# Shortening the tail of the second expert pass: the last expert's low-half cut, per-tile accumulate and store, and an earlier load of the fallback verdict

A Trainium2 kernel in raw Bass, reviewed for correctness before it was run.

## The reference

~~~python
import numpy as np
import jax
import jax.numpy as jnp
def _softmax(x, axis=-1):
    return jax.nn.softmax(x, axis=axis)
def _gelu(x):
    return jax.nn.gelu(x, approximate=True)
def _silu(x):
    return jax.nn.silu(x)
def _sigmoid(x):
    return jax.nn.sigmoid(x)
def _layernorm(x, axis=-1, eps=1e-05):
    m = jnp.mean(x, axis=axis, keepdims=True)
    v = jnp.var(x, axis=axis, keepdims=True)
    return (x - m) / jnp.sqrt(v + eps)
def _scatter_add(tgt, idx, src, axis=0):
    return tgt.at[idx].add(src)
def _segment_sum(src, seg, n):
    return jax.ops.segment_sum(src, seg, n)
kernel_name = 'mk_hybrid_d1_jaxref_r8_02353d'
def setup_inputs(seed: int=0):
    np.random.seed(seed)
    _w = jnp.asarray
    def _L0_attn_a_setup():
        import jax, jax.numpy as jnp
        import numpy as np
        B, L, D_MODEL, D_STATE = (8, 512, 128, 64)
        key = jax.random.key(seed)
        k1, k2, k3, k4 = jax.random.split(key, 4)
        u = jax.random.normal(k1, (B, L, D_MODEL), dtype=jnp.float32)
        A_log = jnp.log(jnp.arange(1, D_STATE + 1, dtype=jnp.float32))
        D = jax.random.normal(k2, (D_MODEL,), dtype=jnp.float32)
        C_re = jax.random.normal(k3, (D_MODEL, D_STATE), dtype=jnp.float32)
        C_im = jax.random.normal(k4, (D_MODEL, D_STATE), dtype=jnp.float32)
        log_dt = jnp.log(jnp.full((D_MODEL,), 0.01, dtype=jnp.float32))
        return {'u': u, 'A_log': A_log, 'D': D, 'C_re': C_re, 'C_im': C_im, 'log_dt': log_dt}
    _L0_attn_a_in = _L0_attn_a_setup()
    def _L0_attn_b_setup():
        import math
        import jax, jax.numpy as jnp
        import numpy as np
        N_EMBD = 128
        N_HEAD = 16
        N_QUERY_SETS = 4
        B, T = (8, 128)
        key = jax.random.key(seed)
        kx, kw1, kw2 = jax.random.split(key, 3)
        C = N_EMBD
        x = jax.random.normal(kx, (B, T, C), dtype=jnp.float32)
        W_attn = jax.random.normal(kw1, ((N_QUERY_SETS + 2) * C, C), dtype=jnp.float32) * (1.0 / math.sqrt(C))
        W_proj = jax.random.normal(kw2, (C, N_QUERY_SETS * C), dtype=jnp.float32) * (1.0 / math.sqrt(N_QUERY_SETS * C))
        return {'x': x, 'W_attn': W_attn, 'W_proj': W_proj}
    _L0_attn_b_in = _L0_attn_b_setup()
    def _L0_ffn_setup():
        import jax, jax.numpy as jnp
        import numpy as np
        D_MODEL = 128
        NUM_EXPERTS = 8
        TOP_K = 2
        B, S = (4, 256)
        key = jax.random.key(seed)
        ks = jax.random.split(key, 7)
        scale_in = 1.0 / np.sqrt(D_MODEL)
        scale_hid = 1.0 / np.sqrt(2 * D_MODEL)
        return {'x': jax.random.normal(ks[0], (B, S, D_MODEL), dtype=jnp.float32), 'Wg': jax.random.normal(ks[1], (D_MODEL, NUM_EXPERTS), dtype=jnp.float32) * scale_in, 'bg': jnp.zeros((NUM_EXPERTS,), dtype=jnp.float32), 'W1': jax.random.normal(ks[2], (NUM_EXPERTS, D_MODEL, 2 * D_MODEL), dtype=jnp.float32) * scale_in, 'b1': jnp.zeros((NUM_EXPERTS, 2 * D_MODEL), dtype=jnp.float32), 'W2': jax.random.normal(ks[3], (NUM_EXPERTS, 2 * D_MODEL, D_MODEL), dtype=jnp.float32) * scale_hid, 'b2': jnp.zeros((NUM_EXPERTS, D_MODEL), dtype=jnp.float32)}
    _L0_ffn_in = _L0_ffn_setup()
    _d = {'L0_attn_a_u': _L0_attn_a_in['u'], 'L0_attn_a_A_log': _L0_attn_a_in['A_log'], 'L0_attn_a_D': _L0_attn_a_in['D'], 'L0_attn_a_C_re': _L0_attn_a_in['C_re'], 'L0_attn_a_C_im': _L0_attn_a_in['C_im'], 'L0_attn_a_log_dt': _L0_attn_a_in['log_dt'], 'L0_attn_b_W_attn': _L0_attn_b_in['W_attn'], 'L0_attn_b_W_proj': _L0_attn_b_in['W_proj'], 'L0_ffn_Wg': _L0_ffn_in['Wg'], 'L0_ffn_bg': _L0_ffn_in['bg'], 'L0_ffn_W1': _L0_ffn_in['W1'], 'L0_ffn_b1': _L0_ffn_in['b1'], 'L0_ffn_W2': _L0_ffn_in['W2'], 'L0_ffn_b2': _L0_ffn_in['b2']}
    _x0 = _d['L0_attn_a_u']
    _d['L0_attn_a_u'] = jax.random.normal(jax.random.fold_in(jax.random.key(seed), 1), (16, 256, 128), dtype=_x0.dtype)
    del _x0
    return _d
def reference(L0_attn_a_u, L0_attn_a_A_log, L0_attn_a_D, L0_attn_a_C_re, L0_attn_a_C_im, L0_attn_a_log_dt, L0_attn_b_W_attn, L0_attn_b_W_proj, L0_ffn_Wg, L0_ffn_bg, L0_ffn_W1, L0_ffn_b1, L0_ffn_W2, L0_ffn_b2):
    def _L0_attn_a_ref(u, A_log, D, C_re, C_im, log_dt):
        import jax, jax.numpy as jnp
        import numpy as np
        B, L, D_MODEL, D_STATE = (8, 512, 128, 64)
        L_ = u.shape[1]
        dt = jnp.exp(log_dt)
        A = -jnp.exp(A_log)
        t = jnp.arange(L_, dtype=u.dtype)
        at = dt[:, None, None] * A[None, None, :] * t[None, :, None]
        K = jnp.einsum('mn,mln->ml', C_re, jnp.exp(at))
        u_f = jnp.fft.rfft(u.transpose(0, 2, 1), n=2 * L_)
        k_f = jnp.fft.rfft(K, n=2 * L_)
        y = jnp.fft.irfft(u_f * k_f, n=2 * L_)[..., :L_]
        return y.transpose(0, 2, 1) + u * D
    def _L0_attn_b_ref(x, W_attn, W_proj):
        import math
        import jax, jax.numpy as jnp
        import numpy as np
        N_EMBD = 128
        N_HEAD = 16
        N_QUERY_SETS = 4
        B, T = (8, 128)
        Bz, Tz, C = x.shape
        hd = C // N_HEAD
        scale = 1.0 / math.sqrt(hd)
        qkv = x @ W_attn.T
        parts = jnp.split(qkv, N_QUERY_SETS + 2, axis=-1)
        k = parts[-2].reshape(Bz, Tz, N_HEAD, hd).transpose(0, 2, 1, 3)
        v = parts[-1].reshape(Bz, Tz, N_HEAD, hd).transpose(0, 2, 1, 3)
        causal = jnp.tril(jnp.ones((Tz, Tz), dtype=bool))
        outs = []
        for g in range(N_QUERY_SETS):
            q = parts[g].reshape(Bz, Tz, N_HEAD, hd).transpose(0, 2, 1, 3)
            att = jnp.einsum('bhqd,bhkd->bhqk', q, k) * scale
            att = jnp.where(causal, att, -jnp.inf)
            att = jax.nn.softmax(att, axis=-1)
            y = jnp.einsum('bhqk,bhkd->bhqd', att, v)
            outs.append(y.transpose(0, 2, 1, 3).reshape(Bz, Tz, C))
        combined = jnp.concatenate(outs, axis=-1)
        return combined @ W_proj.T
    def _L0_ffn_ref(x, Wg, bg, W1, b1, W2, b2):
        import jax, jax.numpy as jnp
        import numpy as np
        D_MODEL = 128
        NUM_EXPERTS = 8
        TOP_K = 2
        B, S = (4, 256)
        Bb, Ss, D = x.shape
        E = Wg.shape[1]
        xf = x.reshape(-1, D)
        logits = xf @ Wg + bg
        probs = jax.nn.softmax(logits, axis=-1)
        w, idx = jax.lax.top_k(probs, TOP_K)
        w = w / jnp.sum(w, axis=-1, keepdims=True)
        comb = jnp.sum(jax.nn.one_hot(idx, E, dtype=xf.dtype) * w[..., None], axis=1)
        h = jax.nn.relu(jnp.einsum('nd,edh->enh', xf, W1) + b1[:, None, :])
        y = jnp.einsum('enh,ehd->end', h, W2) + b2[:, None, :]
        out = jnp.einsum('end,ne->nd', y, comb)
        return out.reshape(Bb, Ss, D)
    x = L0_attn_a_u
    x = x + _L0_attn_a_ref(_layernorm(x, axis=-1), L0_attn_a_A_log, L0_attn_a_D, L0_attn_a_C_re, L0_attn_a_C_im, L0_attn_a_log_dt)
    x = x + _L0_ffn_ref(_layernorm(x, axis=-1), L0_ffn_Wg, L0_ffn_bg, L0_ffn_W1, L0_ffn_b1, L0_ffn_W2, L0_ffn_b2)
    x = x + _L0_attn_b_ref(_layernorm(x, axis=-1), L0_attn_b_W_attn, L0_attn_b_W_proj)
    x = x + _L0_ffn_ref(_layernorm(x, axis=-1), L0_ffn_Wg, L0_ffn_bg, L0_ffn_W1, L0_ffn_b1, L0_ffn_W2, L0_ffn_b2)
    return x
_drawn_inputs = setup_inputs
def setup_inputs(seed=0):
    import zlib
    import numpy as np
    out = dict(_drawn_inputs(seed))
    spreads = {'L0_attn_a_log_dt': (-4.605170249938965, 0.2),
     'L0_ffn_bg': (0.0, 0.8),
     'L0_ffn_b1': (0.0, 0.8),
     'L0_ffn_b2': (0.0, 0.8)}
    factors = {}
    for name, (base, spread) in spreads.items():
        noise = np.random.default_rng([zlib.crc32(name.encode()), seed]).standard_normal(out[name].shape)
        drawn = base * np.exp(spread * noise) if base else spread * noise
        out[name] = jnp.asarray(drawn.astype(out[name].dtype))
    for name, factor in factors.items():
        out[name] = (out[name] * factor).astype(out[name].dtype)
    return out
~~~

## The kernel before

This version passed the check below.

Parts that the change does not touch are left out, as marked.

~~~python
import math
from contextlib import ExitStack
from dataclasses import dataclass
import numpy as np
import concourse.bass as bass
from concourse import mybir
F32 = mybir.dt.float32
F16 = mybir.dt.float16
U32 = mybir.dt.uint32
I32 = mybir.dt.int32
ALU = mybir.AluOpType
ACT = mybir.ActivationFunctionType
AX_X = mybir.AxisListType.X
P = 128
BATCH, SEQ, D = 16, 256, 128
HALVES = SEQ // P
TILES = BATCH * HALVES
STATES = 64
EXPERTS, HIDDEN = 8, 256
HBLK = HIDDEN // P
HEADS, SETS = 16, 4
HD = D // HEADS
EPS = 1e-5
FREQ = 2 * SEQ
BANK = 512
QUARTER = 64
QUARTERS = SEQ // QUARTER
GROUPS = D // 4
GRIDS = ((0, 8), (8, 16), (16, 32), (32, 48), (48, 64))
CONV_BATCHES = 4
CONV_CHUNKS = BATCH // CONV_BATCHES
CONV_TILES = CONV_BATCHES * HALVES
FFN_TILES = 4
FFN_CHUNKS = TILES // FFN_TILES
CH = FFN_TILES * P
QUADS, LANES = 4, 4
SLOT = 32
SCALE = 1.0 / math.sqrt(HD)
PAIRS = SETS // 2
TILE = 3 * BANK
BOTH = None
STEPS_Q = (((0, 0, 0), (1, 0, 0), (2, 1, BOTH)),
# ... lines 43 to 45 left out
SUMS_Q = ((0, 0, 1), (1, 0, 2), (1, 1, 2), (0, 1, 3))
STEPS_B = 4 * QUADS
PROBS = 7
KEYS, SWAPPED = SETS, SETS + 1
RDEN_MIN, RDEN_MAX = 1e-15, 1e25
MASKED = -1e38
WSCALE = 64.0
W_MIN, W_MAX, B1_MAX = 2.0 ** -3, 2.0 ** 7, 2.0 ** 13
B2_SCALE = 4.0
COMB = FFN_TILES * EXPERTS
COMB_ROWS = 3 * COMB
PRODUCTS = ((0, 0), (0, 1), (1, 0))
HRING = 4
LAG = 2
ROWS = 2 * LANES * HD
# ... lines 61 to 81 left out
def shape_constants():
    forward, taps, inverse = dft_constants()
    k = np.arange(P)[:, None]
    return {
# ... lines 86 to 91 left out
        "c_expert": np.tile(np.arange(EXPERTS, dtype=np.float32), (P, FFN_TILES, 1)),
# ... lines 93 to 96 left out
def build_in(nc, dr, out, ctx):
    def sb(name, shape, dt=F32, of=ctx):
        return of.enter_context(nc.sbuf_tensor(name, shape, dt))
    def sem(name):
        return ctx.enter_context(nc.semaphore(name))
    psum = ctx.enter_context(nc.psum_tensor("psum", [P, 8 * BANK], F32))
# ... lines 103 to 140 left out
    with ExitStack() as own:
# ... lines 142 to 148 left out
        w1_whole = sb("w1_whole", [P, EXPERTS, HIDDEN], of=own)
        w2_whole = sb("w2_whole", [P, EXPERTS * HBLK, D], of=own)
        b2_whole = sb("b2_whole", [COMB_ROWS, CH], of=own)
        neg_a, dt, z = sb("neg_a", [P, 1], of=own), sb("dt", [P, 2 * GROUPS], of=own), sb("z", [P, 2 * GROUPS], of=own)
# ... lines 153 to 159 left out
        yhat = sb("yhat", [P, 2, 4, BANK], of=own)
    with ExitStack() as own:
        at_x = sb("at_x", [P, 2, 2, SEQ], F16, of=own)
        parts = sb("parts", [P, 2, 2, SETS + 2, SEQ], F16, of=own)
        qstack = sb("qstack", [P, 2, QUADS, SETS, SEQ], F16, of=own)
        kstack = sb("kstack", [P, 2, QUADS, SEQ], F16, of=own)
        vstack = sb("vstack", [P, 2, HALVES, 2 * HD + HEADS * SLOT], of=own)
        with ExitStack() as inner:
            sb("prob_first_steps", [P, 2, TILE], of=inner)
            hidden_first = sb("hidden_first", [P, HRING, HBLK, CH], of=inner)
            hidden_parts_first = sb("hidden_parts_first", [P, HRING, 2, HBLK, CH], F16, of=inner)
        prob = sb("prob", [P, PROBS, TILE], of=own)
        o_tok = sb("o_tok", [P, 2, BANK], of=own)
        o_norm = sb("o_norm", [P, PAIRS, 2 * 2 * LANES, SLOT], of=own)
        rden = sb("rden", [P, 2, QUADS, 2 * 2 * LANES, 2], of=own)
        o_rows = sb("o_rows", [P, PAIRS, HALVES, 2, P], of=own)
    with ExitStack() as own:
        hidden_second = sb("hidden_second", [P, HRING, HBLK, CH], of=own)
        hidden_parts_second = sb("hidden_parts_second", [P, HRING, 2, HBLK, CH], F16, of=own)
    with ExitStack() as own:
        hidden_whole = sb("hidden_whole", [P, HRING, HBLK, CH], of=own)
        gen_w1 = sb("gen_w1", [P, EXPERTS, HIDDEN], of=own)
        gen_w2 = sb("gen_w2", [P, EXPERTS * HBLK, D], of=own)
    with ExitStack() as own:
        gen_xt = sb("gen_xt", [P, SEQ], of=own)
        gen_qk = sb("gen_qk", [P, SETS + 1, SEQ], of=own)
# ... lines 186 to 196 left out
    BH = BATCH * HEADS
    kept_x = nc.dram_tensor("kept_x", [P, TILES, D], F32, kind="Internal").ap()
    scratch = nc.dram_tensor("qk_parts", [2, ROWS, QUADS, SETS + 2, SEQ], F16, kind="Internal").ap()
    dq = nc.dram_tensor("gen_q", [BH, SETS, HD, SEQ], F32, kind="Internal").ap()
    dk = nc.dram_tensor("gen_k", [BH, HD, SEQ], F32, kind="Internal").ap()
    dv = nc.dram_tensor("gen_v_rows", [BH, SEQ, HD], F32, kind="Internal").ap()
    do = nc.dram_tensor("gen_o", [BH, SETS, SEQ, HD], F32, kind="Internal").ap()
    x_tiles = dr["L0_attn_a_u"].rearrange("b (h p) m -> p (b h) m", p=P)
    out_tiles = out.rearrange("b (h p) m -> p (b h) m", p=P)
    w1_rows = dr["L0_ffn_W1"].rearrange("e d h -> d e h")
    w2_rows = dr["L0_ffn_W2"].rearrange("e (k p) d -> p (e k) d", p=P)
    s_cols, s_small, s_forward, s_taps, s_inverse, s_w1, s_w2, s_expw, s_attw = (sem(n) for n in (
        "landed_tap_cols", "landed_small", "landed_forward", "landed_taps", "landed_inverse", "landed_w1", "landed_w2",
        "landed_expert_rows", "landed_attn_weights"))
    s_x = [sem(f"landed_x{i}") for i in range(CONV_CHUNKS)]
    s_kept, s_stored = sem("kept_x_stored"), sem("out_stored")
    SMALL, EXPW, ATTW = 2 * 16, 6 * 16, 2 * 16
    @dataclass
# ... lines 215 to 220 left out
    def new_norm(tag):
        return Norm(*(sem(f"{tag}_{n}") for n in ("bn_stats", "bn_aggr", "var_eps", "rstd", "normed")))
    conv_norm, expert_norm, mixed_norm = new_norm("conv"), new_norm("expert"), new_norm("mixed")
    half_ready = sem("minus_half_set")
    dt_ready, z_ready, leaped, weight_zeroed, weight_ready, gridded, gridded_too, powered, tapped = (sem(n) for n in (
        "neg_a_dt", "z_ready", "leaped", "weight_zeroed", "weight_ready", "gridded", "gridded_by_gpsimd", "powered",
        "tapped"))
    ktap_copied, khat_up, khat_copied = sem("ktap_copied"), sem("khat_up"), sem("khat_copied")
    ktap_moved, skip_added = sem("ktap_moved"), sem("skip_added")
    rows_first, rows_second, taps_turned = sem("first_tap_rows"), sem("second_tap_rows"), sem("taps_turned")
    scaled, high_cut, low_cut, qkv_low = (sem(n) for n in ("weights_scaled", "high_cut", "low_cut", "qkv_low_cut"))
    LOWS = 2 * CONV_CHUNKS
    b2_high, b2_cut = sem("b2_high_cut"), sem("b2_cut")
    transformed, multiplied, combined, inverted, conv_out = (sem(n) for n in (
        "transformed", "multiplied", "combined", "inverted", "conv_out"))
    offset_ready, route_offset, conv_normed, fold_first, summed_up, differed = (sem(n) for n in (
        "offset_ready", "route_offset", "conv_normed_by_scalar", "first_folded", "fold_sums", "fold_differences"))
    xt_up, xt_copied, xt_high, xt_low, logit_up, routed, gap_exp = (sem(n) for n in (
        "xt_up", "xt_copied", "xt_high", "xt_low", "logits_up", "routed", "gap_exp"))
    combt_up, combt_copied, base_up, based = (sem(n) for n in ("comb_t_up", "comb_t_copied", "base_up", "based"))
    hid_up, relued, low_first, low_second, down_up, accum = (sem(n) for n in (
        "hidden_up", "relued", "low_first_half", "low_second_half", "down_up", "accumulated"))
    STEPS = 13
    STACK = 2 * 2 * LANES * 16
    ranged, range_up, counted, count_up, judged = (sem(n) for n in (
        "weight_ranged", "weight_range_up", "counted", "count_up", "judged"))
    zeroed, at_up, at_high, at_low, qkv_up, hi_done, lo_done, v_up, v_copied = (sem(n) for n in (
        "v_zeroed", "at_x_up", "at_x_high", "at_x_low", "qkv_up", "qk_high", "qk_low", "v_up", "v_copied"))
    s_parts = [sem(f"parts_stored{i}") for i in range(2)]
    s_stack = [sem(f"stack_landed{i}") for i in range(2)]
    scored, exped, masked, weighed = (sem(n) for n in (
        "scored", "exped", "masked", "weighed"))
    turned, inverted_den, o_normed, rows_up, in_count, projected, attn_done = (sem(n) for n in (
        "out_turned", "den_inverted", "out_normed", "rows_turned", "range_counted", "projected", "attn_done"))
    g_stream, g_weights = sem("gen_stream_landed"), sem("gen_weights_landed")
    g_pe, g_act, g_dve, g_dma = (sem(n) for n in ("gen_tensor", "gen_scalar", "gen_vector", "gen_dma"))
    l_in, l_p, l_v, l_t, l_a, l_out = (sem(n) for n in (
        "loop_loads", "loop_tensor", "loop_vector", "loop_inverse", "loop_scalar", "loop_stores"))
    IN, PEN, VN, AN, OUTN = 16 * (2 + HALVES), 3, 5, 2, 16 * SETS
    @dataclass
    class Experts:
# ... lines 262 to 264 left out
        y: object
        hidden: object
        hidden_parts: object
        w1: object
        w2: object
    first = Experts(0, False, stream, mixed, hidden_first, hidden_parts_first, w1, w2)
    second = Experts(FFN_CHUNKS, False, stream, mixed, hidden_second, hidden_parts_second, w1, w2)
    gen_first = Experts(2 * FFN_CHUNKS, True, stream, mixed, hidden_whole, None, gen_w1, gen_w2)
    gen_second = Experts(3 * FFN_CHUNKS, True, stream, mixed, hidden_whole, None, gen_w1, gen_w2)
    def vector_norm_stats(e, norm, i, x, t0, n):
        for t in range(t0, t0 + n):
# ... lines 276 to 289 left out
    def vector_norm_tiles(e, norm, i, x, t0, n):
        e.wait_ge(norm.rstd, i + 1)
        for t in range(t0, t0 + n):
            last = e.tensor_scalar(normed[:, t, :], x[:, t, :], meanvar[:, t, 0:1], rstd[:, t:t + 1],
                                   ALU.subtract, ALU.mult)
        return last
    def vector_norm_out(e, norm, i, x, t0, n):
        vector_norm_tiles(e, norm, i, x, t0, n).then_inc(norm.out, 1)
    def conv_source(t):
        return mirror[:, t // HALVES, :] if t % HALVES else stream[:, t, :]
    def vector_conv_stats(e, ch):
        tiles = range(ch * CONV_TILES, (ch + 1) * CONV_TILES)
# ... lines 302 to 317 left out
    def vector_conv_first(e):
        e.wait_ge(conv_norm.rstd, 1)
        for t in range(CONV_TILES):
            last = e.tensor_scalar(normed[:, t, :], conv_source(t), meanvar[:, t, 0:1], rstd[:, t:t + 1], ALU.subtract,
                                   ALU.mult)
        last.then_inc(conv_norm.out, 1)
        e.wait_ge(conv_norm.out, 1)
        for n, op in enumerate((ALU.add, ALU.subtract)):
            fold(e, 0, n, op).then_inc(fold_first, 1)
    def scalar_conv_normed(e, ch):
# ... lines 328 to 332 left out
    def fold(e, ch, n, op):
        halves = normed[:, ch * CONV_TILES:(ch + 1) * CONV_TILES, :].rearrange("p (b h) m -> p h b m", h=HALVES)
        return e.tensor_tensor(folded[:, ch % 2, n, :].rearrange("p (b m) -> p b m", m=D), halves[:, 0], halves[:, 1], op)
    def wait_to_fold(e, ch):
        e.wait_ge(conv_normed, ch)
# ... lines 338 to 342 left out
    def vector_fold(e, ch):
        wait_to_fold(e, ch)
        fold(e, ch, 1, ALU.subtract).then_inc(differed, 1)
    def sync_loads(e):
        def load_x(i):
# ... lines 348 to 477 left out
    CUTS = [(flat, [cut[:, k].rearrange("p e h -> p (e h)") for k in range(2)])
# ... lines 479 to 494 left out
    def vector_cut_biases(e):
# ... lines 496 to 498 left out
        e.scalar_tensor_tensor(out=b2_parts[low, :], in0=b2_whole[low, :], scalar=B2_SCALE, in1=b2_parts[low, :],
                               op0=ALU.mult, op1=ALU.subtract).then_inc(b2_cut, 1)
    def gpsimd_low_weights(e, i, n):
        flat, (high, low) = CUTS[i]
# ... lines 503 to 507 left out
    FORWARD_ORDER = (0, 2, 1, 3)
# ... lines 509 to 531 left out
    def gpsimd_combine(e, ch):
# ... lines 533 to 535 left out
        for f in range(2):
            e.wait_ge(multiplied, 8 * ch + 4 * f + 2)
            e.tensor_tensor(yhat[:, s, f, :], prod[:, f, 0, :], prod[:, f, 1, :], ALU.subtract).then_inc(combined, 1)
            e.wait_ge(multiplied, 8 * ch + 4 * f + 4)
            e.tensor_tensor(yhat[:, s, 2 + f, :], prod[:, f, 2, :], prod[:, f, 3, :], ALU.add).then_inc(combined, 1)
# ... lines 541 to 599 left out
    def scalar_xt(e, m, ch):
        n, s = m.at + ch, ch % 2
        e.wait_ge(xt_up, n + 1)
        if n >= 2:
            e.wait_ge(hid_up, HBLK * EXPERTS * (n - 1))
        e.copy(xt[:, s, :], bank(6)).then_inc(xt_copied, 1)
        if not m.whole:
            e.copy(xt_parts[:, s, 0, :], bank(6)).then_inc(xt_high, 1)
    def gpsimd_xt_low(e, m, ch):
        s = ch % 2
        e.wait_ge(xt_high, m.at + ch + 1)
        e.tensor_tensor(xt_parts[:, s, 1, :], xt[:, s, :], xt_parts[:, s, 0, :], ALU.subtract).then_inc(xt_low, 1)
    def tensor_logits(e, m, ch):
        n, s = m.at + ch, ch % 2
# ... lines 614 to 622 left out
    def vector_top(e, m, ch):
# ... lines 624 to 635 left out
        last.then_inc(routed, 1)
        e.tensor_tensor(gap[:, s, :], top[:, s, :, 1], top[:, s, :, 0], ALU.subtract).then_inc(routed, 1)
    def scalar_gap(e, m, ch):
        n, s = m.at + ch, ch % 2
# ... lines 640 to 655 left out
    def vector_comb(e, m, ch):
# ... lines 657 to 665 left out
        if n >= 2:
            e.wait_ge(accum, EXPERTS * (n - 1))
        e.tensor_tensor(comb[:, s], pick[:, s, 0], pick[:, s, 1], ALU.add).then_inc(routed, 1)
        whole = comb[:, s].rearrange("p t x -> p (t x)")
# ... lines 670 to 673 left out
        e.wait_ge(routed, at + 11)
        e.tensor_tensor(comb_parts[:, s, 2, :], whole, comb_parts[:, s, 0, :], ALU.subtract).then_inc(routed, 1)
    def vector_combine(e, m, ch):
        vector_pick(e, m, ch)
# ... lines 678 to 717 left out
    def tensor_up(e, m, ch, ex):
        s, i = ch % 2, (m.at + ch) * EXPERTS + ex
        if ex == 0 and not m.whole:
            e.wait_ge(xt_high, m.at + ch + 1)
            e.wait_ge(xt_low, m.at + ch + 1)
        for k in range(HBLK):
            u = HBLK * i + k
            if u >= 4:
                e.wait_ge(relued, u - 3)
            cols = slice(k * P, (k + 1) * P)
            if m.whole:
# ... lines 729 to 734 left out
    def scalar_relu(e, m, ch, ex):
        i = (m.at + ch) * EXPERTS + ex
        r = i % HRING
        scale = 1.0 if m.whole else 1.0 / WSCALE
        for k in range(HBLK):
            u = HBLK * i + k
            e.wait_ge(hid_up, u + 1)
            if k == 0 and i >= HRING:
                e.wait_ge(down_up, i - HRING + 1)
            bias = b1[:, ex * HBLK + k:ex * HBLK + k + 1]
            last = e.activation(m.hidden[:, r, k, :], bank(u % 4), ACT.Relu, scale=scale, bias=bias)
            if not m.whole:
                last = e.activation(m.hidden_parts[:, r, 0, k, :], bank(u % 4), ACT.Relu, scale=scale, bias=bias)
            last.then_inc(relued, 1)
    def vector_low(e, m, ch, ex):
        i = (m.at + ch) * EXPERTS + ex
        r = i % HRING
        e.wait_ge(relued, HBLK * i + 1)
        e.tensor_tensor(m.hidden_parts[:, r, 1, 0, :], m.hidden[:, r, 0, :], m.hidden_parts[:, r, 0, 0, :],
                        ALU.subtract).then_inc(low_first, 1)
    def gpsimd_low(e, m, ch, ex):
        i = (m.at + ch) * EXPERTS + ex
        r = i % HRING
        e.wait_ge(relued, HBLK * i + 2)
        e.tensor_tensor(m.hidden_parts[:, r, 1, 1, :], m.hidden[:, r, 1, :], m.hidden_parts[:, r, 0, 1, :],
                        ALU.subtract).then_inc(low_second, 1)
    def down_bank(m, i):
        return 7 if m is first and i == EXPERTS * FFN_CHUNKS - 1 else 4 + i % 2
    def tensor_down(e, m, ch, ex):
        i = (m.at + ch) * EXPERTS + ex
        r, to = i % HRING, bank(down_bank(m, i))
        if m.whole:
            e.wait_ge(relued, HBLK * (i + 1))
            terms = [(m.hidden[:, r, k], m.w2[:, ex * HBLK + k, :]) for k in range(HBLK)]
        else:
            e.wait_ge(low_first, i + 1)
            e.wait_ge(low_second, i + 1)
            terms = [(m.hidden_parts[:, r, h_part, k], m.w2[:, w_part, ex * HBLK + k, :])
                     for k in range(HBLK) for h_part, w_part in PRODUCTS]
        if i >= 2:
            e.wait_ge(accum, i - 1)
        if down_bank(m, i) == 7:
            e.wait_ge(based, FFN_CHUNKS)
        for t in range(FFN_TILES):
            for n, (h_, w_) in enumerate(terms):
                last = e.matmul(to[:, t * P:(t + 1) * P], h_[:, t * P:(t + 1) * P], w_, start=(n == 0),
                                stop=(n == len(terms) - 1))
        last.then_inc(down_up, 1)
    def vector_accumulate(e, m, ch, ex):
        s, i, t0 = ch % 2, (m.at + ch) * EXPERTS + ex, ch * FFN_TILES
        e.wait_ge(down_up, i + 1)
        if ex == 0:
            e.wait_ge(based, m.at + ch + 1)
        else:
            e.wait_ge(accum, i)
        for t in range(FFN_TILES):
            last = e.scalar_tensor_tensor(out=m.y[:, t0 + t, :], in0=bank(down_bank(m, i))[:, t * P:(t + 1) * P],
                                          scalar=comb_y[:, s, t, ex:ex + 1], in1=m.y[:, t0 + t, :], op0=ALU.mult,
                                          op1=ALU.add)
        last.then_inc(accum, 1)
    def lagging(ch, ex):
        i = ch * EXPERTS + ex - LAG
        return divmod(i, EXPERTS) if i >= 0 else None
    TAIL = [divmod(FFN_CHUNKS * EXPERTS - LAG + i, EXPERTS) for i in range(LAG)]
    def vector_mixed_stats(e, ch):
        e.wait_ge(accum, EXPERTS * (ch + 1))
        vector_norm_stats(e, mixed_norm, ch, mixed, ch * FFN_TILES, FFN_TILES)
    def vector_mixed_normed(e, ch):
        e.wait_ge(xt_up, ch + 1)
        vector_norm_out(e, mixed_norm, ch, mixed, ch * FFN_TILES, FFN_TILES)
    def vector_mixed_normed_half(e, ch, half):
        t0 = ch * FFN_TILES
        if half == 0:
            e.wait_ge(xt_up, ch + 1)
            vector_norm_tiles(e, mixed_norm, ch, mixed, t0, FFN_TILES // 2)
        else:
            vector_norm_out(e, mixed_norm, ch, mixed, t0 + FFN_TILES // 2, FFN_TILES // 2)
    def gpsimd_mixed_rstd(e, ch):
        gpsimd_norm_rstd(e, mixed_norm, ch, ch * FFN_TILES, FFN_TILES)
    RANGE_STEPS = EXPERTS + 3
    def vector_range(e, step):
        if step < EXPERTS:
            for n, part in enumerate((w1[:, 0, step, :],
                                      w2[:, 0, HBLK * step:HBLK * (step + 1), :].rearrange("p k d -> p (k d)"))):
                at = n * EXPERTS + step
                last = e.tensor_reduce(widest[:, at:at + 1], part, AX_X, ALU.max, apply_absolute_value=True)
# ... lines 821 to 847 left out
    def at_bank(b):
        return 7 if b == 0 else 6
    def tensor_at_x(e, b):
        e.wait_ge(mixed_norm.out, HALVES * b // FFN_TILES + 1)
# ... lines 852 to 867 left out
    def vector_at_x_low(e, b):
        e.wait_ge(at_high, b + 1)
        e.tensor_tensor(at_x[:, b % 2, 1, :], bank(at_bank(b))[:, 0:SEQ], at_x[:, b % 2, 0, :], ALU.subtract)\
         .then_inc(at_low, 1)
    def qkv_bank(b, j):
        return (6, 7, 6)[j] if b == 0 else 6
    def qkv_sets(j):
        return range(2 * j, min(2 * j + 2, SETS + 1))
    def tensor_qk(e, b, j):
        e.wait_ge(at_low, b + 1)
# ... lines 878 to 911 left out
    def vector_qk_low(e, b, j):
        e.wait_ge(hi_done, 3 * b + j + 1)
        high = qk_places(b, j, 0) if j < 2 else parts[:, b % 2, 0, KEYS:KEYS + 1, :].to_broadcast([P, 2, SEQ])
        e.scalar_tensor_tensor(out=qk_places(b, j, 1), in0=qk_source(b, j), scalar=1.0 / WSCALE, in1=high, op0=ALU.mult,
                               op1=ALU.subtract).then_inc(lo_done, 1)
    def sync_stack(e, b):
        s = b % 2
# ... lines 919 to 962 left out
    def tensor_scores(e, n):
# ... lines 964 to 967 left out
        elif n == 1:
            e.wait_ge(accum, EXPERTS * FFN_CHUNKS - 1)
        else:
            e.wait_ge(relued, HBLK * EXPERTS * FFN_CHUNKS)
        if n % STEPS_B == 0:
            e.wait_ge(s_stack[s], STACK * (b // 2 + 1))
# ... lines 974 to 1009 left out
    def tensor_weigh(e, n):
# ... lines 1011 to 1014 left out
        if n == 0:
            e.wait_ge(accum, EXPERTS * FFN_CHUNKS)
        elif t == 0:
            e.wait_ge(turned, n // 4)
# ... lines 1019 to 1094 left out
    def vector_judge(e):
        e.wait_ge(counted, 2)
        e.tensor_scalar(bad_scores[:], good[0:1, 0:1], float(P * P) - 0.5, None, ALU.is_lt)\
         .then_inc(judged, 1)
        e.wait_ge(ranged, EXPERTS + 6)
        e.wait_ge(judged, 1)
        e.tensor_tensor(bad[:], bad_scores[:], bad_weights[:], ALU.max).then_inc(judged, 1)
    def vector_conv(e):
        vector_conv_stats(e, 2)
# ... lines 1104 to 1298 left out
    def gpsimd_first(e):
# ... lines 1300 to 1307 left out
        for ch in range(FFN_CHUNKS):
            for ex in range(EXPERTS):
                gpsimd_low(e, first, ch, ex)
                gpsimd_ahead(e, ch, ex)
                if ch + 1 < FFN_CHUNKS:
# ... lines 1313 to 1348 left out
        for due in TAIL:
            tensor_down(e, second, *due)
    def scalar_second(e):
        e.wait_ge(scored, LAST)
        for ch in range(FFN_CHUNKS):
            for ex in range(EXPERTS):
                scalar_relu(e, second, ch, ex)
                if (ch, ex) == (0, 0):
                    scalar_comb_t(e, second, 0)
                if ch + 1 < FFN_CHUNKS:
                    scalar_route(e, second, ch + 1, routing_step(ch + 1, ex))
    def vector_second(e):
        for ch in range(FFN_CHUNKS):
            for ex in range(EXPERTS):
                vector_low(e, second, ch, ex)
                if (ch, ex) == (0, 0):
                    vector_turn(e, LAST // 4 - 1)
                    vector_rows(e, BATCH - 1)
                if (ch, ex) == (0, 1):
                    vector_base(e, second, 0)
                if due := lagging(ch, ex):
                    vector_accumulate(e, second, *due)
                if (ch, ex) == (0, 2):
                    vector_attended(e, BATCH - 1, 0)
                    vector_attended(e, BATCH - 1, 1)
                if (ch, ex) in ((0, 3), (0, 4)):
                    vector_bounds(e, BATCH - 2, ex - 3)
                if (ch, ex) in ((0, 5), (0, 6)):
                    vector_bounds(e, BATCH - 1, ex - 5)
                if ch + 1 < FFN_CHUNKS:
                    vector_route(e, second, ch + 1, routing_step(ch + 1, ex))
# ... lines 1380 to 1383 left out
                if ch == FFN_CHUNKS - 1:
                    if ex == 0:
                        vector_count_rows(e)
                    elif ex == 2:
                        vector_range(e, EXPERTS + 1)
                        vector_count(e)
                    elif ex == 3:
                        vector_range(e, EXPERTS + 2)
                    elif ex == 4:
                        vector_judge(e)
        for due in TAIL:
            vector_accumulate(e, second, *due)
    def gpsimd_second(e):
        for ch in range(FFN_CHUNKS):
            for ex in range(EXPERTS):
                gpsimd_low(e, second, ch, ex)
                if ch < 2 and ex == 5:
                    gpsimd_route_rstd(e, second, FFN_CHUNKS - 2 + ch)
                if ch + 1 < FFN_CHUNKS:
                    gpsimd_route(e, second, ch + 1, routing_step(ch + 1, ex))
    def sync_store(e, m, ch, stored_of):
        t0 = ch * FFN_TILES
        e.wait_ge(accum, EXPERTS * (m.at + ch + 1))
        e.dma_start(out_tiles[:, t0:t0 + FFN_TILES, :], mixed[:, t0:t0 + FFN_TILES, :]).then_inc(stored_of, 16)
    LAST = BATCH * STEPS_B
    STARTS = [divmod(n, STEPS_B) for n in range(LAST)]
    def tensor_beside(e, b, at):
        if b + 2 < BATCH and at == 0:
            tensor_at_x(e, b + 2)
        if b + 2 < BATCH and at in (4, 8, 12):
            tensor_qk(e, b + 2, at // 4 - 1)
        if 0 < b < BATCH - 1 and at in (7, 11):
            tensor_project(e, b - 1, at // 8)
        if b + 1 < BATCH and at == 15:
            tensor_v(e, b + 1)
        if b + 1 == BATCH:
# ... lines 1420 to 1435 left out
    def scalar_attention(e):
        for n in range(LAST):
            if n == 2:
                e.wait_ge(down_up, EXPERTS * FFN_CHUNKS)
            scalar_exp(e, n)
            if n == LAST - STEPS_B:
# ... lines 1442 to 1495 left out
    MAIN = 2 * FFN_CHUNKS * EXPERTS
    GEN = 3 * FFN_CHUNKS * EXPERTS
    WROTE = 16 * (SETS + 1 + HALVES)
# ... lines 1499 to 1515 left out
    def vector_general_experts(e, m):
        for ch in range(FFN_CHUNKS):
# ... lines 1518 to 1522 left out
            for ex in range(EXPERTS):
                vector_accumulate(e, m, ch, ex)
            if m is gen_first:
                e.wait_ge(accum, EXPERTS * (m.at + ch + 1))
                vector_norm_stats(e, mixed_norm, FFN_CHUNKS + ch, mixed, ch * FFN_TILES, FFN_TILES)
                vector_norm_out(e, mixed_norm, FFN_CHUNKS + ch, mixed, ch * FFN_TILES, FFN_TILES)
    def gpsimd_general_experts(e, m):
        for ch in range(FFN_CHUNKS):
            gpsimd_route_rstd(e, m, ch)
            if m is gen_first:
                gpsimd_norm_rstd(e, mixed_norm, FFN_CHUNKS + ch, ch * FFN_TILES, FFN_TILES)
    def sync_general(e):
        e.dma_start(stream[:], kept_x).then_inc(g_stream, 16)
        e.dma_start(gen_w1[:], w1_rows).then_inc(g_weights, 16)
        e.dma_start(gen_w2[:], w2_rows).then_inc(g_weights, 16)
        e.wait_ge(accum, GEN)
        e.wait_ge(mixed_norm.out, 2 * FFN_CHUNKS)
        e.dma_start(gen_masked[:], dr["c_masked"]).then_inc(g_dma, 16)
# ... lines 1541 to 1550 left out
        e.sem_inc(l_out, 1)
        with e.Fori(0, BH) as i:
            e.wait_ge(l_out, i * OUTN + 1)
            e.dma_start(q_h[:], dq[bass.ds(i, 1)].rearrange("a g d t -> d (a g) t")).then_inc(l_in, 16)
# ... lines 1555 to 1561 left out
                            o_h[:, g * HALVES:(g + 1) * HALVES, :]).then_inc(l_out, 16)
        e.wait_ge(l_out, BH * OUTN + 1)
        for t in range(TILES):
            b, h = divmod(t, HALVES)
            if t:
                e.wait_ge(g_dve, t)
            for n in range(HEADS):
                e.dma_start(
                    gen_tok[:].rearrange("p (g l c d) -> p g l c d", g=SETS, l=LANES, d=HD)[:, :, n % LANES, n // LANES, :],
                    do[b * HEADS + n, :, h * P:(h + 1) * P, :].rearrange("g t d -> t g d")).then_inc(g_dma, 16)
        e.wait_ge(g_dve, TILES)
        e.dma_start(gen_w1[:], w1_rows).then_inc(g_weights, 16)
        e.dma_start(gen_w2[:], w2_rows).then_inc(g_weights, 16)
        for ch in range(FFN_CHUNKS):
            sync_store(e, gen_second, ch, s_stored)
        e.wait_ge(s_stored, 2 * 16 * FFN_CHUNKS)
    def tensor_general(e):
        tensor_general_experts(e, gen_first, 32)
        e.wait_ge(accum, GEN)
        e.wait_ge(mixed_norm.out, 2 * FFN_CHUNKS)
        for b in range(BATCH):
            if b:
                e.wait_ge(g_dma, 16 + WROTE * b)
            for h in range(HALVES):
                last = e.transpose(psum[:, h * P:(h + 1) * P], normed[:, HALVES * b + h, :], eye[:])
            last.then_inc(g_pe, 1)
            e.wait_ge(g_act, 2 * b + 1)
            for g in range(SETS + 1):
                e.matmul(psum[:, (g + 1) * BANK:(g + 1) * BANK + SEQ], wqkv[:, g * D:(g + 1) * D], gen_xt[:], start=True,
                         stop=True)
            for h in range(HALVES):
# ... lines 1593 to 1595 left out
        e.wait_ge(g_dma, 16 + WROTE * BATCH)
        with e.Fori(0, BH) as i:
            e.wait_ge(l_in, i * IN + IN)
            for g in range(SETS):
# ... lines 1600 to 1618 left out
        e.wait_ge(l_out, BH * OUTN + 1)
        for t in range(TILES):
            e.wait_ge(g_dma, 16 + WROTE * BATCH + 16 * HEADS * (t + 1))
            for g in range(SETS):
# ... lines 1623 to 1628 left out
            last.then_inc(g_pe, 1)
        e.wait_ge(g_dve, TILES)
        tensor_general_experts(e, gen_second, 64)
    def scalar_general(e):
        scalar_general_experts(e, gen_first)
        e.wait_ge(accum, GEN)
        for b in range(BATCH):
            e.wait_ge(g_pe, 2 * b + 1)
# ... lines 1637 to 1645 left out
        e.wait_ge(g_dma, 16 + WROTE * BATCH)
        with e.Fori(0, BH) as i:
            e.wait_ge(l_v, i * VN + 3)
            for n in range(SETS * HALVES):
# ... lines 1650 to 1653 left out
            e.copy(turned_w[:].rearrange("p g n -> p (g n)"), psum[:, SETS * BANK:2 * SETS * BANK]).then_inc(l_a, 1)
        for t in range(TILES):
            e.wait_ge(g_pe, 2 * BATCH + 2 * t + 1)
            e.copy(gen_rows[:], psum[:, 0:SETS * P]).then_inc(g_act, 1)
        e.wait_ge(g_dve, TILES)
        scalar_general_experts(e, gen_second)
    def vector_general(e):
        e.wait_ge(g_stream, 16)
        vector_general_experts(e, gen_first)
        e.wait_ge(g_dma, 16 + WROTE * BATCH)
        with e.Fori(0, BH) as i:
            e.wait_ge(l_p, i * PEN + 1)
            for g in range(SETS):
# ... lines 1667 to 1673 left out
            e.wait_ge(l_a, i * AN + 1)
            e.reciprocal(inv_total[:], total[:]).then_inc(l_t, 1)
            e.wait_ge(l_t, i + 1)
            e.tensor_tensor(weights[:], weights[:], inv_total[:].rearrange("p (n a) -> p n a", a=1).to_broadcast(
                [P, SETS * HALVES, SEQ]), ALU.mult).then_inc(l_v, 1)
            e.wait_ge(l_p, i * PEN + 3)
            e.tensor_copy(o_h[:], psum[:, 0:SETS * HALVES * HD].rearrange("p (n d) -> p n d", d=HD)).then_inc(l_v, 1)
        for t in range(TILES):
            e.wait_ge(g_pe, 2 * BATCH + 2 * t + 2)
            e.tensor_tensor(stream[:, t, :], psum[:, BANK:BANK + D], mixed[:, t, :], ALU.add).then_inc(g_dve, 1)
        e.wait_ge(g_dve, TILES)
        vector_general_experts(e, gen_second)
    def gpsimd_general(e):
        gpsimd_general_experts(e, gen_first)
        gpsimd_general_experts(e, gen_second)
    def unless_good(e, body):
        e.wait_ge(accum, MAIN)
        e.wait_ge(judged, 2)
        e.wait_ge(s_stored, 16 * FFN_CHUNKS)
        with e.If(e.value_load(bad[0:1, 0:1], min_val=0, max_val=1)):
            body(e)
    def sync_program(e):
        sync_loads(e)
        sync_keep(e)
        for b in range(BATCH):
            sync_stack(e, b)
        for ch in range(FFN_CHUNKS):
            sync_store(e, second, ch, s_stored)
        unless_good(e, sync_general)
    def gpsimd_program(e):
        e.memset(minus_half[:], -0.5).then_inc(half_ready, 1)
        e.wait_ge(half_ready, 1)
        gpsimd_taps(e)
        gpsimd_conv(e)
        gpsimd_first(e)
        gpsimd_attention(e)
        gpsimd_second(e)
        unless_good(e, gpsimd_general)
    def scalar_program(e):
        scalar_taps(e)
        scalar_conv(e)
        scalar_xt(e, first, 0)
        scalar_gap(e, first, 0)
        scalar_first(e)
        scalar_attention(e)
        scalar_second(e)
        unless_good(e, scalar_general)
    def vector_program(e):
        vector_taps(e)
        vector_conv(e)
        vector_first(e)
        vector_attention(e)
        vector_second(e)
        unless_good(e, vector_general)
    def tensor_program(e):
        tensor_taps(e)
        tensor_conv(e)
        tensor_first(e)
        tensor_attention(e)
        tensor_second(e)
        unless_good(e, tensor_general)
    block = ctx.enter_context(nc.Block())
    block.sync(sync_program)
    block.gpsimd(gpsimd_program)
    block.scalar(scalar_program)
    block.vector(vector_program)
    block.tensor(tensor_program)
OUT_SHAPE = (BATCH, SEQ, D)
def kernel(**inputs):
    import concourse.bacc as bacc
    from concourse.bass_utils import run_bass_kernel_spmd
    arrays = {k: np.ascontiguousarray(v) for k, v in inputs.items()
              if k not in ("L0_attn_b_W_attn", "L0_attn_b_W_proj", "L0_ffn_b1", "L0_attn_a_C_im",
                           "L0_attn_a_C_re", "L0_attn_a_A_log", "L0_attn_a_log_dt")}
    c_re = np.asarray(inputs["L0_attn_a_C_re"]).reshape(2, 2, GROUPS, STATES).transpose(1, 3, 2, 0)
    log_dt = np.asarray(inputs["L0_attn_a_log_dt"]).reshape(2, 2, 1, GROUPS).transpose(1, 2, 3, 0)
    arrays["tap_cols"] = np.ascontiguousarray(np.concatenate(
        [c_re.reshape(P, 2 * GROUPS), np.broadcast_to(log_dt, c_re.shape).reshape(P, 2 * GROUPS),
         np.tile(np.arange(QUARTER, dtype=np.float32), (P, 1)),
         np.tile(np.asarray(inputs["L0_attn_a_A_log"]), 2)[:, None]], axis=1))
# ... lines 1754 to 1759 left out
    arrays["b1_cols"] = np.ascontiguousarray(
        np.concatenate([np.asarray(inputs["L0_ffn_b1"]).reshape(EXPERTS * HBLK, P), b2]).T)
    blocks = np.zeros((3, FFN_TILES, EXPERTS, FFN_TILES, D), np.float32)
    for t in range(FFN_TILES):
# ... lines 1764 to 1767 left out
    dr = {k: nc.dram_tensor(k, a.shape, mybir.dt.from_np(a.dtype), kind="ExternalInput").ap()
          for k, a in arrays.items()}
    out = nc.dram_tensor("out", OUT_SHAPE, F32, kind="ExternalOutput").ap()
    build(nc, dr, out)
    r = run_bass_kernel_spmd(nc, [arrays], core_ids=[0])
    return r.results[0]["out"]
~~~

## The change

The change shortens the end of the kernel, where nothing is left to overlap with. The second low half of the very last expert moves from GpSimd to VectorE. That expert's down product is handed over tile by tile, so accumulation and the final stores start before the whole block is done. Each engine also loads the fallback flag before its final waits, and only the sync engine waits for the stores on the normal path.

~~~diff
--- before.py
+++ after.py
@@ -237,8 +237,9 @@
         "offset_ready", "route_offset", "conv_normed_by_scalar", "first_folded", "fold_sums", "fold_differences"))
     xt_up, xt_copied, xt_high, xt_low, logit_up, routed, gap_exp = (sem(n) for n in (
         "xt_up", "xt_copied", "xt_high", "xt_low", "logits_up", "routed", "gap_exp"))
     combt_up, combt_copied, base_up, based = (sem(n) for n in ("comb_t_up", "comb_t_copied", "base_up", "based"))
+    last_down, last_accum = sem("last_expert_down"), sem("last_expert_accumulated")
     hid_up, relued, low_first, low_second, down_up, accum = (sem(n) for n in (
         "hidden_up", "relued", "low_first_half", "low_second_half", "down_up", "accumulated"))
     STEPS = 13
     STACK = 2 * 2 * LANES * 16
@@ -751,16 +752,23 @@
         r = i % HRING
         e.wait_ge(relued, HBLK * i + 1)
         e.tensor_tensor(m.hidden_parts[:, r, 1, 0, :], m.hidden[:, r, 0, :], m.hidden_parts[:, r, 0, 0, :],
                         ALU.subtract).then_inc(low_first, 1)
+    def vector_low_last(e):
+        r = (2 * EXPERTS * FFN_CHUNKS - 1) % HRING
+        e.wait_ge(relued, HBLK * 2 * EXPERTS * FFN_CHUNKS)
+        e.tensor_tensor(second.hidden_parts[:, r, 1, 1, :], second.hidden[:, r, 1, :],
+                        second.hidden_parts[:, r, 0, 1, :], ALU.subtract).then_inc(low_second, 1)
     def gpsimd_low(e, m, ch, ex):
         i = (m.at + ch) * EXPERTS + ex
         r = i % HRING
         e.wait_ge(relued, HBLK * i + 2)
         e.tensor_tensor(m.hidden_parts[:, r, 1, 1, :], m.hidden[:, r, 1, :], m.hidden_parts[:, r, 0, 1, :],
                         ALU.subtract).then_inc(low_second, 1)
     def down_bank(m, i):
         return 7 if m is first and i == EXPERTS * FFN_CHUNKS - 1 else 4 + i % 2
+    def is_last(m, ch, ex):
+        return m is second and (ch, ex) == (FFN_CHUNKS - 1, EXPERTS - 1)
     def tensor_down(e, m, ch, ex):
         i = (m.at + ch) * EXPERTS + ex
         r, to = i % HRING, bank(down_bank(m, i))
         if m.whole:
@@ -778,20 +786,29 @@
         for t in range(FFN_TILES):
             for n, (h_, w_) in enumerate(terms):
                 last = e.matmul(to[:, t * P:(t + 1) * P], h_[:, t * P:(t + 1) * P], w_, start=(n == 0),
                                 stop=(n == len(terms) - 1))
+            if is_last(m, ch, ex) and t + 1 < FFN_TILES:
+                last.then_inc(last_down, 1)
         last.then_inc(down_up, 1)
     def vector_accumulate(e, m, ch, ex):
         s, i, t0 = ch % 2, (m.at + ch) * EXPERTS + ex, ch * FFN_TILES
-        e.wait_ge(down_up, i + 1)
+        if not is_last(m, ch, ex):
+            e.wait_ge(down_up, i + 1)
         if ex == 0:
             e.wait_ge(based, m.at + ch + 1)
         else:
             e.wait_ge(accum, i)
         for t in range(FFN_TILES):
+            if is_last(m, ch, ex) and t + 1 < FFN_TILES:
+                e.wait_ge(last_down, t + 1)
+            elif is_last(m, ch, ex):
+                e.wait_ge(down_up, i + 1)
             last = e.scalar_tensor_tensor(out=m.y[:, t0 + t, :], in0=bank(down_bank(m, i))[:, t * P:(t + 1) * P],
                                           scalar=comb_y[:, s, t, ex:ex + 1], in1=m.y[:, t0 + t, :], op0=ALU.mult,
                                           op1=ALU.add)
+            if is_last(m, ch, ex) and t + 1 < FFN_TILES:
+                last.then_inc(last_accum, 1)
         last.then_inc(accum, 1)
     def lagging(ch, ex):
         i = ch * EXPERTS + ex - LAG
         return divmod(i, EXPERTS) if i >= 0 else None
@@ -1360,8 +1377,10 @@
     def vector_second(e):
         for ch in range(FFN_CHUNKS):
             for ex in range(EXPERTS):
                 vector_low(e, second, ch, ex)
+                if (ch, ex) == (FFN_CHUNKS - 1, EXPERTS - 1):
+                    vector_low_last(e)
                 if (ch, ex) == (0, 0):
                     vector_turn(e, LAST // 4 - 1)
                     vector_rows(e, BATCH - 1)
                 if (ch, ex) == (0, 1):
@@ -1395,13 +1414,23 @@
             vector_accumulate(e, second, *due)
     def gpsimd_second(e):
         for ch in range(FFN_CHUNKS):
             for ex in range(EXPERTS):
-                gpsimd_low(e, second, ch, ex)
+                if (ch, ex) != (FFN_CHUNKS - 1, EXPERTS - 1):
+                    gpsimd_low(e, second, ch, ex)
                 if ch < 2 and ex == 5:
                     gpsimd_route_rstd(e, second, FFN_CHUNKS - 2 + ch)
                 if ch + 1 < FFN_CHUNKS:
                     gpsimd_route(e, second, ch + 1, routing_step(ch + 1, ex))
+    STORED = 16 * (FFN_CHUNKS - 1 + FFN_TILES)
+    def sync_store_last(e):
+        for t in range(FFN_TILES):
+            if t + 1 < FFN_TILES:
+                e.wait_ge(last_accum, t + 1)
+            else:
+                e.wait_ge(accum, 2 * EXPERTS * FFN_CHUNKS)
+            at = TILES - FFN_TILES + t
+            e.dma_start(out_tiles[:, at:at + 1, :], mixed[:, at:at + 1, :]).then_inc(s_stored, 16)
     def sync_store(e, m, ch, stored_of):
         t0 = ch * FFN_TILES
         e.wait_ge(accum, EXPERTS * (m.at + ch + 1))
         e.dma_start(out_tiles[:, t0:t0 + FFN_TILES, :], mixed[:, t0:t0 + FFN_TILES, :]).then_inc(stored_of, 16)
@@ -1573,9 +1602,9 @@
         e.dma_start(gen_w1[:], w1_rows).then_inc(g_weights, 16)
         e.dma_start(gen_w2[:], w2_rows).then_inc(g_weights, 16)
         for ch in range(FFN_CHUNKS):
             sync_store(e, gen_second, ch, s_stored)
-        e.wait_ge(s_stored, 2 * 16 * FFN_CHUNKS)
+        e.wait_ge(s_stored, STORED + 16 * FFN_CHUNKS)
     def tensor_general(e):
         tensor_general_experts(e, gen_first, 32)
         e.wait_ge(accum, GEN)
         e.wait_ge(mixed_norm.out, 2 * FFN_CHUNKS)
@@ -1685,54 +1714,59 @@
         vector_general_experts(e, gen_second)
     def gpsimd_general(e):
         gpsimd_general_experts(e, gen_first)
         gpsimd_general_experts(e, gen_second)
-    def unless_good(e, body):
+    def verdict(e):
+        e.wait_ge(judged, 2)
+        return e.value_load(bad[0:1, 0:1], min_val=0, max_val=1)
+    def unless_good(e, body, found):
         e.wait_ge(accum, MAIN)
-        e.wait_ge(judged, 2)
-        e.wait_ge(s_stored, 16 * FFN_CHUNKS)
-        with e.If(e.value_load(bad[0:1, 0:1], min_val=0, max_val=1)):
+        with e.If(found):
+            e.wait_ge(s_stored, STORED)
             body(e)
     def sync_program(e):
         sync_loads(e)
         sync_keep(e)
         for b in range(BATCH):
             sync_stack(e, b)
-        for ch in range(FFN_CHUNKS):
+        for ch in range(FFN_CHUNKS - 1):
             sync_store(e, second, ch, s_stored)
-        unless_good(e, sync_general)
+        found = verdict(e)
+        sync_store_last(e)
+        e.wait_ge(s_stored, STORED)
+        unless_good(e, sync_general, found)
     def gpsimd_program(e):
         e.memset(minus_half[:], -0.5).then_inc(half_ready, 1)
         e.wait_ge(half_ready, 1)
         gpsimd_taps(e)
         gpsimd_conv(e)
         gpsimd_first(e)
         gpsimd_attention(e)
         gpsimd_second(e)
-        unless_good(e, gpsimd_general)
+        unless_good(e, gpsimd_general, verdict(e))
     def scalar_program(e):
         scalar_taps(e)
         scalar_conv(e)
         scalar_xt(e, first, 0)
         scalar_gap(e, first, 0)
         scalar_first(e)
         scalar_attention(e)
         scalar_second(e)
-        unless_good(e, scalar_general)
+        unless_good(e, scalar_general, verdict(e))
     def vector_program(e):
         vector_taps(e)
         vector_conv(e)
         vector_first(e)
         vector_attention(e)
         vector_second(e)
-        unless_good(e, vector_general)
+        unless_good(e, vector_general, verdict(e))
     def tensor_program(e):
         tensor_taps(e)
         tensor_conv(e)
         tensor_first(e)
         tensor_attention(e)
         tensor_second(e)
-        unless_good(e, tensor_general)
+        unless_good(e, tensor_general, verdict(e))
     block = ctx.enter_context(nc.Block())
     block.sync(sync_program)
     block.gpsimd(gpsimd_program)
     block.scalar(scalar_program)
~~~

## The check

The check is the build for the chip, then a run in the instruction-level simulator with its race detector on. The run must end, and the outputs must be finite and agree with the reference within bounds. The ways it can end:

A. it passes
B. a data race: two accesses to the same memory (SBUF, PSUM or DRAM) that nothing orders, a PSUM bank conflict among them
C. a semaphore race: a wait that different increments can meet, or an increment or clear that is not ordered with a wait and can change what the wait sees
D. deadlock or hang: instructions wait on each other for ever, whether the build finds the cycle, the simulator stops, or the run times out
E. NaN or inf turns up in an output or on the way
F. wrong values: finite, but they differ from the reference by more than the check allows
G. a read of memory that was never written or still holds another tile's data, or an access out of bounds
H. the build refuses the kernel: no space, an operand or instruction that the hardware rules do not allow, or a check of the builder such as low-precision accumulation
I. the chip stops the program with an error

## The review, before the run

Constants: FFN_CHUNKS = 8, EXPERTS = 8, HBLK = 2, HRING = 4, LAG = 2. The last expert has i = 127, ring slot 3 and down bank 4 + 127 % 2 = 5.

**`low_second`, the place that deserves the least trust.** Before the change only GpSimd raised it, once per expert in order, so `e.wait_ge(low_second, i + 1)` meant that experts 0..i were cut. Now GpSimd raises it 127 times and `vector_low_last` raises it once.

The final wait, for 128, needs every increment and is sound. The wait for 127, in `tensor_down` of expert 126, is different. It can be met by GpSimd's 127, or by GpSimd's first 126 plus VectorE's one. It is exact only if VectorE's increment is ordered after GpSimd's cut of expert 126, or after that wait.

VectorE's chain before the increment:
- `vector_low_last` waits for `relued` 256, which is ScalarE's second block of expert 127.
- ScalarE needed `hid_up` 256 and `down_up` 124.
- VectorE's latest earlier accumulate is expert 124, with `down_up` 125. That shows `low_second` reached 125.
- Its accumulate of expert 125 comes after `vector_low_last` in program order.

TensorE issues the downs of 126 and 127 from `TAIL`, after `tensor_up` of 127, so `hid_up` 256 says nothing about the wait for 127. GpSimd's cut of 126 waits only for `relued` 254, and nothing in VectorE's chain waits for it. If VectorE came first, TensorE would read `hidden_parts[:, 2, 1, 1, :]` before GpSimd had written it.

In practice ScalarE spends four 512-column activations between `relued` 254 and 256, so the values probably come out right. A check on order still sees a wait that different increments can meet. Before the change the file gave each engine its own semaphore for the low halves (`low_first` and `low_second`).

**PSUM bank 5, second suspicion.** All four tiles of the last down product lie in one 2 KiB bank. After `last_down` reaches t + 1, VectorE reads columns of tile t. TensorE goes straight on to tile t + 1 in the same bank and partitions, with no wait between. Only different columns separate them. The Trainium skill's PSUM page says that a TensorE write and a VectorE access in one bank and quadrant collide even at disjoint columns. The old code waited for `down_up` after all four tiles. This is a second fault under a bank-level check, but it comes at expert 127, after the wait in question.

**Checked and found safe.**
- `last_down`: TensorE gives 3 increments in order, and VectorE waits for 1, 2, 3. Tile 3 uses `down_up` 128, still raised once for this expert.
- `last_accum`: VectorE gives 3 increments, and sync waits for 1, 2, 3 and then `accum` 128. Each store reads only its finished tile (28 + t), while VectorE writes a different tile.
- `accum` still rises once per expert, and `e.wait_ge(accum, i)` still precedes the in-place update.
- `vector_low_last` indices: r = 127 % 4 = 3 and `relued` 256 = 2·127 + 2, the same as the GpSimd version. Slot 3 was released by `down_up` 124 before ScalarE refilled it.
- `s_stored`: 7·16 + 4·16 = 176 = `STORED`. Sync waits for the full total before the end, and the fallback waits for `STORED + 128`.
- `verdict`: `judged` reaches 2 in `vector_judge` at (7, 4). VectorE's own load follows its own increments, so there is no cycle.
- Stores 0..6 still precede the verdict on sync. Because VectorE does not depend on sync there, nothing deadlocks.
- Shapes, dtypes and numerics match the code that was replaced. No memory is newly read before it is written, apart from the race above.

Chances: A 0.13, B 0.33, C 0.47, D 0.02, E 0.01, F 0.01, G 0.01, H 0.01, I 0.01.

Forecast: C.

## The result

The version failed with a semaphore race.

~~~text
SemaphoreRace: DVE (I-8455) increments semaphore 181:low_second_half from 127 to 128 and is not ordered after PE (I-18325)'s wait for it >= 126, which can be met by Pool (I-2308) (incremented it to 126) and also by this update: on hardware the wait may pass after either.
~~~

## The repair

A later version passed the same check. Against the failing version:

~~~diff
--- before.py
+++ after.py
@@ -232,19 +232,19 @@
     LOWS = 2 * CONV_CHUNKS
     b2_high, b2_cut = sem("b2_high_cut"), sem("b2_cut")
     transformed, multiplied, combined, inverted, conv_out = (sem(n) for n in (
         "transformed", "multiplied", "combined", "inverted", "conv_out"))
     offset_ready, route_offset, conv_normed, fold_first, summed_up, differed = (sem(n) for n in (
         "offset_ready", "route_offset", "conv_normed_by_scalar", "first_folded", "fold_sums", "fold_differences"))
     xt_up, xt_copied, xt_high, xt_low, logit_up, routed, gap_exp = (sem(n) for n in (
         "xt_up", "xt_copied", "xt_high", "xt_low", "logits_up", "routed", "gap_exp"))
     combt_up, combt_copied, base_up, based = (sem(n) for n in ("comb_t_up", "comb_t_copied", "base_up", "based"))
-    last_down, last_accum = sem("last_expert_down"), sem("last_expert_accumulated")
+    low_last, last_down, last_accum = sem("last_expert_low"), sem("last_expert_down"), sem("last_expert_accumulated")
     hid_up, relued, low_first, low_second, down_up, accum = (sem(n) for n in (
         "hidden_up", "relued", "low_first_half", "low_second_half", "down_up", "accumulated"))
     STEPS = 13
     STACK = 2 * 2 * LANES * 16
     ranged, range_up, counted, count_up, judged = (sem(n) for n in (
         "weight_ranged", "weight_range_up", "counted", "count_up", "judged"))
     zeroed, at_up, at_high, at_low, qkv_up, hi_done, lo_done, v_up, v_copied = (sem(n) for n in (
         "v_zeroed", "at_x_up", "at_x_high", "at_x_low", "qkv_up", "qk_high", "qk_low", "v_up", "v_copied"))
     s_parts = [sem(f"parts_stored{i}") for i in range(2)]
@@ -751,65 +751,72 @@
         i = (m.at + ch) * EXPERTS + ex
         r = i % HRING
         e.wait_ge(relued, HBLK * i + 1)
         e.tensor_tensor(m.hidden_parts[:, r, 1, 0, :], m.hidden[:, r, 0, :], m.hidden_parts[:, r, 0, 0, :],
                         ALU.subtract).then_inc(low_first, 1)
     def vector_low_last(e):
         r = (2 * EXPERTS * FFN_CHUNKS - 1) % HRING
         e.wait_ge(relued, HBLK * 2 * EXPERTS * FFN_CHUNKS)
         e.tensor_tensor(second.hidden_parts[:, r, 1, 1, :], second.hidden[:, r, 1, :],
-                        second.hidden_parts[:, r, 0, 1, :], ALU.subtract).then_inc(low_second, 1)
+                        second.hidden_parts[:, r, 0, 1, :], ALU.subtract).then_inc(low_last, 1)
     def gpsimd_low(e, m, ch, ex):
         i = (m.at + ch) * EXPERTS + ex
         r = i % HRING
         e.wait_ge(relued, HBLK * i + 2)
         e.tensor_tensor(m.hidden_parts[:, r, 1, 1, :], m.hidden[:, r, 1, :], m.hidden_parts[:, r, 0, 1, :],
                         ALU.subtract).then_inc(low_second, 1)
     def down_bank(m, i):
         return 7 if m is first and i == EXPERTS * FFN_CHUNKS - 1 else 4 + i % 2
     def is_last(m, ch, ex):
         return m is second and (ch, ex) == (FFN_CHUNKS - 1, EXPERTS - 1)
+    def down_place(m, ch, ex, t):
+        if is_last(m, ch, ex):
+            return bank(t)[:, 0:P]
+        return bank(down_bank(m, (m.at + ch) * EXPERTS + ex))[:, t * P:(t + 1) * P]
     def tensor_down(e, m, ch, ex):
         i = (m.at + ch) * EXPERTS + ex
-        r, to = i % HRING, bank(down_bank(m, i))
+        r = i % HRING
         if m.whole:
             e.wait_ge(relued, HBLK * (i + 1))
             terms = [(m.hidden[:, r, k], m.w2[:, ex * HBLK + k, :]) for k in range(HBLK)]
         else:
             e.wait_ge(low_first, i + 1)
-            e.wait_ge(low_second, i + 1)
+            if is_last(m, ch, ex):
+                e.wait_ge(low_last, 1)
+            else:
+                e.wait_ge(low_second, i + 1)
             terms = [(m.hidden_parts[:, r, h_part, k], m.w2[:, w_part, ex * HBLK + k, :])
                      for k in range(HBLK) for h_part, w_part in PRODUCTS]
         if i >= 2:
             e.wait_ge(accum, i - 1)
         if down_bank(m, i) == 7:
             e.wait_ge(based, FFN_CHUNKS)
         for t in range(FFN_TILES):
             for n, (h_, w_) in enumerate(terms):
-                last = e.matmul(to[:, t * P:(t + 1) * P], h_[:, t * P:(t + 1) * P], w_, start=(n == 0),
+                last = e.matmul(down_place(m, ch, ex, t), h_[:, t * P:(t + 1) * P], w_, start=(n == 0),
                                 stop=(n == len(terms) - 1))
             if is_last(m, ch, ex) and t + 1 < FFN_TILES:
                 last.then_inc(last_down, 1)
         last.then_inc(down_up, 1)
     def vector_accumulate(e, m, ch, ex):
         s, i, t0 = ch % 2, (m.at + ch) * EXPERTS + ex, ch * FFN_TILES
         if not is_last(m, ch, ex):
             e.wait_ge(down_up, i + 1)
         if ex == 0:
             e.wait_ge(based, m.at + ch + 1)
         else:
             e.wait_ge(accum, i)
         for t in range(FFN_TILES):
             if is_last(m, ch, ex) and t + 1 < FFN_TILES:
                 e.wait_ge(last_down, t + 1)
             elif is_last(m, ch, ex):
                 e.wait_ge(down_up, i + 1)
-            last = e.scalar_tensor_tensor(out=m.y[:, t0 + t, :], in0=bank(down_bank(m, i))[:, t * P:(t + 1) * P],
+            last = e.scalar_tensor_tensor(out=m.y[:, t0 + t, :], in0=down_place(m, ch, ex, t),
                                           scalar=comb_y[:, s, t, ex:ex + 1], in1=m.y[:, t0 + t, :], op0=ALU.mult,
                                           op1=ALU.add)
             if is_last(m, ch, ex) and t + 1 < FFN_TILES:
                 last.then_inc(last_accum, 1)
         last.then_inc(accum, 1)
     def lagging(ch, ex):
         i = ch * EXPERTS + ex - LAG
         return divmod(i, EXPERTS) if i >= 0 else None
     TAIL = [divmod(FFN_CHUNKS * EXPERTS - LAG + i, EXPERTS) for i in range(LAG)]
~~~

## Which parts matter

Each of these was run through the same check:

- only the part of the repair at lines 241 to 241 (from `last_down, last_accum = sem("last_expert_down"), sem("last_expert_accu`) of the failing version: failed with a semaphore race, as before
- the repair without its part at lines 760 to 760 (from `second.hidden_parts[:, r, 0, 1, :], ALU.subtract).then_inc(low_second,`) of the failing version: failed with a semaphore race, as before
- the repair without its part at lines 779 to 779 (from `e.wait_ge(low_second, i + 1)`) of the failing version: deadlocked ("DeadlockException: Deadlock detected! / simulate(): machine quiescent with 9 timeline(s) still parked — deadlock: /   core 0 I-18379: parked on SemWait { wait: SyncWait { sync_type: semaphore, id: 182, ant_name: Some("low_second_half"), wait_mode: sem_ge_imm, wait_value: Some(128), wait_reg: None }, receive_overhead_ns: 12 }")
- the repair without its part at lines 806 to 806 (from `last = e.scalar_tensor_tensor(out=m.y[:, t0 + t, :], in0=bank(down_ban`) of the failing version: passed the check

## Why

**The fault.** `vector_low_last` raises a semaphore that GpSimd already raises, through `.then_inc(low_second, 1)`. GpSimd raises `low_second` once per expert, for experts 0 to 126. VectorE now raises it once more, for expert 127. TensorE waits with `e.wait_ge(low_second, i + 1)`, which counts increments and cannot tell whose they are.

**The arithmetic.** The tool names TensorE's wait for 126. In `tensor_down` that is i + 1 with i = 125, and it means that experts 0 to 125 are cut.

VectorE reaches its increment in the trip (7, 7) of `vector_second`, after `e.wait_ge(relued, HBLK * 2 * EXPERTS * FFN_CHUNKS)`, that is 256. The accumulate of expert 125 follows it in program order. The last accumulate before it is that of expert 124, which waited for `down_up` 125. This proves only that TensorE had passed its wait for `low_second` 125.

ScalarE's path adds `hid_up` 256 and `down_up` 124. Neither proves that the wait for 126 is over.

TensorE's loop body in that trip is left out, but the instruction numbers fit that reading. One down is 3 waits and 4 × 6 matmuls, 27 instructions. The parked wait for 128 in the deadlocked part run, I-18379, is 54 after I-18325. So two whole downs, and no up product, lie between the two waits.

A bad order that the semaphores allow: GpSimd has cut experts 0 to 124, so the count is 125. VectorE adds its one, and the count is 126. TensorE passes and reads `hidden_parts[:, 1, 1, 1, :]` (slot 125 % 4 = 1) before GpSimd has written it. That slot still holds the low half of expert 121.

In the simulated run the increment went from 127 to 128, so GpSimd was ahead there. The checker objects to what the order permits. The wait for 127 is exposed in the same way, but the tool names only the wait for 126.

**What removes it.** Two lines work together:
- `.then_inc(low_last, 1)` in `vector_low_last`. Without it the run failed with a semaphore race, as before.
- The branch `e.wait_ge(low_last, 1)` in `tensor_down`. Without it TensorE waits for `low_second` 128, although only 127 increments are made, and the run deadlocked on exactly that wait.

The declaration of `low_last` on line 241 is needed by both, but alone it left the race. This is a cure. `low_second` again has one writer that counts in order, so a value names an expert. `low_last` has one increment and one wait.

**What is not part of it.** `down_place` moves the four tiles of the last product from bank 5 to banks 0 to 3. Those banks are free by then, since `low_last` follows `relued` 256. The run without the line 806 part passed, so that line does not remove the race. The smallest repair of the semaphore race suggested is lines 241, 760 and 779 alone; not run. It would leave VectorE reading bank 5 while TensorE writes it, which by the Trainium skill's PSUM page is a collision on a chip.

**What stays open.** With line 806 reverted but the matmul line changed, VectorE would by the code read bank 5, last written by expert 125's down, while expert 127's product lies in banks 0 to 3. That run still passed, and nothing shown says why. It does not show that version to be right. No run has the semaphore repaired and the last product still in one bank, so it is not known whether the checker would object to the overlap in bank 5.

## On a chip

Yes, it could: by the code, a late GpSimd would let TensorE multiply a stale low half, and the Trainium skill's SBUF page says that a VectorE instruction with two SBUF inputs and a GpSimd instruction that reads SBUF can block each other for a whole instruction. The stale bytes are only a low-order fp16 correction, so the error would be small and would depend on timing. No chip run is shown.

## The review in hindsight

The forecast was right. The deciding step was to list everything that orders VectorE's increment and find that the chain stops early: "That shows `low_second` reached 125."

There is one flaw. The review singled out the wait for 127 and the mix of "GpSimd's first 126 plus VectorE's one". Its own bound of 125 left the wait for 126 just as open, met by 125 plus one, and that is the wait the tool named. It had noted that the accumulate of expert 125 "comes after `vector_low_last` in program order", so the unproven range was 126 and 127. TensorE's order in that trip is left out and is no blame.

The remark that the values "probably come out right" fits the printed count from 127 to 128. The second suspicion, the shared bank 5, was neither confirmed nor cleared by any run. The repair moves those tiles to separate banks, but the listed runs do not test the old layout with the semaphore fixed.

## What to carry to other kernels

When one piece of work moves to another engine, look at the semaphore it raises. If a counting semaphore gains a second incrementer, check every wait on it, not only the last, and find the highest value proven reached before the new increment: an intermediate wait above that value may be met with the help of the wrong engine's increment. A semaphore of its own for the moved piece, with the one wait that needs it switched over, removed the race here. Both ends must change: here, changing only the increment deadlocked, and changing only the wait left the race.
